# A change to a kernel

A Trainium2 kernel in raw Bass. Each change is traced through the code before it is run; then its result is given, and at the end why.

## The inputs

The reference program's inputs, by name, type and shape:

~~~text
r_bottom_output: float32 [2048, 128]
ids: int32 [2048, 26]
tbl_0: float32 [1250, 128]
tbl_1: float32 [12500, 128]
tbl_2: float32 [1250, 128]
tbl_3: float32 [12500, 128]
tbl_4: float32 [125000, 128]
tbl_5: float32 [1250, 128]
tbl_6: float32 [1000, 128]
tbl_7: float32 [1250, 128]
tbl_8: float32 [12500, 128]
tbl_9: float32 [1250, 128]
tbl_10: float32 [12500, 128]
tbl_11: float32 [12500, 128]
tbl_12: float32 [1250, 128]
tbl_13: float32 [12500, 128]
tbl_14: float32 [1000, 128]
tbl_15: float32 [12500, 128]
tbl_16: float32 [12500, 128]
tbl_17: float32 [1000, 128]
tbl_18: float32 [1250, 128]
tbl_19: float32 [1250, 128]
tbl_20: float32 [1000, 128]
tbl_21: float32 [1000, 128]
tbl_22: float32 [1250, 128]
tbl_23: float32 [1250, 128]
tbl_24: float32 [1250, 128]
tbl_25: float32 [1250, 128]
W_top1: float32 [479, 512]
b_top1: float32 [512]
W_top2: float32 [512, 256]
b_top2: float32 [256]
W_top3: float32 [256, 1]
~~~

## The kernel

This version passes the check below. Lines that stand in the diff are not repeated here, as marked.

~~~python
import concourse.bass as bass
import numpy as np
from concourse import mybir
from contextlib import ExitStack
P = 128
BATCH = 2048
TILES = BATCH // P
D = 128
TABLES = 26
SLOTS = TABLES + 1
PAD = 32
NG = SLOTS - 1
HALF = SLOTS // 2
PAIRS = SLOTS * (SLOTS - 1) // 2
# ... lines 15 to 40 stand in the diff
def folded_pairs():
    out = []
    for e in range(HALF, HALF + PAIRS):
        r, c = e // NG, e % NG
        if c >= HALF - r:
            out.append((HALF - r, c + 1))
        else:
            out.append((HALF + r, HALF + 1 + r + c))
    return out
def build(nc, table, rows_in, hot_ids, hot_tables, bottom_t, w1, b1, w2, row_vecs, out):
# ... lines 51 to 61 stand in the diff
        def ps(name, shape, dt=fp32):
            return ctx.enter_context(nc.psum_tensor(name, shape, dt))
# ... lines 64 to 80 stand in the diff
        fill_mask = sb("fill_mask", [P, HALF - 1, HALF - 1])
        ZT = [sb(f"ZT{s}", [P, len(CHUNKS), 2, P]) for s in range(2)]
        w1_sb = sb("w1_sb", [P, len(CHUNKS) + 1, N1])
        w2_sb = sb("w2_sb", [P, C1, N2])
        b1_sb = sb("b1_sb", [P, C1])
        vec_sb = sb("vec_sb", [P, 2, N2])
# ... lines 87 to 106 stand in the diff
        mask_ones = sem("mask_ones")
        mask_ready = sem("mask_ready")
        rows_counted = sem("rows_counted")
        rows_wide = sem("rows_wide")
        pads_zero = sem("pads_zero")
        part0 = sem("part0")
        part1 = sem("part1")
        rest = sem("rest")
# ... lines 115 to 122 stand in the diff
        z_ready = sem("z_ready")
        folded_high = sem("folded_high")
        folded_all = sem("folded_all")
        zt_full = sem("zt_full")
        zt_moved = sem("zt_moved")
        h1_full = sem("h1_full")
        h1_moved = sem("h1_moved")
        h2_full = sem("h2_full")
        h2_moved = sem("h2_moved")
        prod_done = sem("prod_done")
        y_out = sem("y_out")
        block = ctx.enter_context(nc.Block())
# ... lines 135 to 175 stand in the diff
        @block.gpsimd
        def _(pool):
            pool.memset(ident[:], 0.0).then_inc(ident_zero, 1)
            pool.wait_ge(ident_zero, 1)
            pool.affine_select(out=ident[:], in_=ident[:], compare_op=ALU.not_equal, fill=1.0, base=0,
                               pattern=[[-1, P]], channel_multiplier=1).then_inc(ident_ready, 1)
            pool.iota(row_number[:], pattern=[[ROWS, HC_MAX]], base=0, channel_multiplier=1
                      ).then_inc(rows_counted, 1)
            pool.memset(fill_mask[:], 1.0).then_inc(mask_ones, 1)
            pool.wait_ge(mask_ones, 1)
            pool.affine_select(out=fill_mask[:], in_=fill_mask[:], compare_op=ALU.is_ge, fill=0.0,
# ... lines 187 to 346 stand in the diff
                dve.wait_ge(folded_high, t + 1)
                first = PAD * (HALF - 1) + HALF + 1 + PAD + 1
                low = Z[:].rearrange("p g f -> p (g f)")[:, first:first + (PAD + 1) * (HALF - 1)]
                dve.copy_predicated(folded[:, 1:HALF, 0:HALF - 1], fill_mask[:].bitcast(i32),
# ... lines 351 to 510 stand in the diff
    from concourse import mybir as _mybir
    from concourse.bass_utils import run_bass_kernel_spmd as _run
    tables = [_np.asarray(inputs[f"tbl_{f}"]) for f in range(TABLES)]
    hot, rest = pick([t.shape[0] for t in tables])
    ids = _np.asarray(inputs["ids"])
# ... lines 516 to 534 stand in the diff
        "b1": _np.asarray(inputs["b_top1"]).reshape(C1, P).T,
# ... lines 536 to 542 stand in the diff
        a = _np.ascontiguousarray(a)
        arrays[f"in_{name}_dram"] = a
        dram[name] = nc.dram_tensor(f"in_{name}_dram", a.shape, _mybir.dt.from_np(a.dtype), kind="ExternalInput").ap()
    out = nc.dram_tensor("out_0_dram", (P, TILES), _mybir.dt.float32, kind="ExternalOutput").ap()
    build(nc, dram["table"], dram["rows"], dram["hot_ids"], [dram[f"hot{u}"] for u in range(HOT)],
          dram["bottom_t"], dram["w1"], dram["b1"], dram["w2"], dram["vecs"], out)
    r = _run(nc, [arrays], core_ids=[0])
    return _np.asarray(r.results[0]["out_0_dram"]).reshape(BATCH, 1)
~~~

## The check

Each version is built for the chip and then run in the instruction-level simulator with its race detector on. The run must end, and the outputs must be finite and agree with the reference within bounds. A version can fail by a data race, a semaphore race, a deadlock, NaN or inf, wrong values, a read of memory that it has not written, or a refusal by the build. The simulator fills memory that was never written with NaN and refuses most reads of bytes that still belong to an earlier tile. The race detector takes semaphore waits and drains, with what follows from them, as order. Queue order serves between TensorE's matmuls and transposes, except in the row-tile case below; on another engine it does not order a compute instruction's write after an earlier compute instruction's read, whatever the distance. It also counts as data races, when nothing orders them, two engines on one PSUM bank and 32-partition quadrant, reads included; two matmuls from different row tiles of one tiling mode into one bank and quadrant; and two Pool instructions in which different Q7 cores both read or both write the same 16 partitions, the cores being counted from each operand's start partition. A wait on an engine's compute instruction covers its earlier compute instructions. Most reads of SBUF or PSUM bytes last written under another tensor's name are refused, padding included.

## Change 1, to the kernel above

~~~diff
--- before.py
+++ after.py
@@ -15,26 +15,41 @@
 N1, N2 = 512, 256
 C1 = N1 // P
 PARTS = 3
-HOT = 6
-GATHERED = TABLES - HOT
+ALWAYS = 16
+SOMETIMES = 4
+HOT = TABLES - ALWAYS
+HOT_BASE = HOT - SOMETIMES
 FOUR = 4
-UNITS = GATHERED // FOUR
 BLOCKS = P // PAD
-BOTTOM_SLOT = GATHERED
-HOT_SLOT = GATHERED + 1
+TILE_COLUMNS = BLOCKS * (1 + ALWAYS // FOUR)
+BOTTOM_SLOT = ALWAYS + SOMETIMES
 ROWS = 125
-RING = 10
-QUAD = 4
-WIDE = QUAD * P
-HALF_WIDE = WIDE // 2
-STAGES = 3
+RING = 7
+XTILES = 4
+WIDE = 2 * P
+STAGES = 4
+PIECES = 4
 GROUPS_PER_BANK = 16
 CHUNKS = [min(P, PAIRS - P * c) for c in range(-(-PAIRS // P))]
+GROUPS = TILES // 2
+HOTS = [HOT_BASE, HOT, HOT, HOT_BASE, HOT, HOT, HOT_BASE, HOT]
+FIRST = [sum(HOTS[:n]) for n in range(GROUPS + 1)]
+LOOKUPS = [(n, u) for n in range(GROUPS) for u in range(HOTS[n])]
+UNITS = []
+for _t in range(TILES):
+    if HOTS[_t // 2] == HOT_BASE:
+        UNITS.append((_t, None))
+    UNITS += [(_t, _j) for _j in range(BLOCKS)]
+UNITS_OF = {b: [n for n, (t, j) in enumerate(UNITS) if BLOCKS * t + (j or 0) == b] for b in range(TILES * BLOCKS)}
+JOBS = [(2 * m, 2 * m + 1) for m in range(GROUPS - 1)] + [(TILES - 2,), (TILES - 1,)]
+JOB_OF = {t: (g, tiles.index(t)) for g, tiles in enumerate(JOBS) for t in tiles}
+def hot_slot(u):
+    return BOTTOM_SLOT + 1 + u if u < HOT_BASE else ALWAYS + u - HOT_BASE
 def pick(rows):
     order = sorted(range(TABLES), key=lambda f: (rows[f], f))
-    return sorted(order[:HOT], key=lambda f: (rows[f], f)), sorted(order[HOT:])
+    return order[:HOT], sorted(order[HOT:])
 def features(hot, gathered):
-    return [1 + f for f in gathered] + [0] + [1 + f for f in hot]
+    return [1 + f for f in gathered + hot[HOT_BASE:]] + [0] + [1 + f for f in hot[:HOT_BASE]]
 def pair_row(a, b):
     f, g = min(a, b), max(a, b)
     return f * SLOTS - f * (f + 1) // 2 + g - f - 1
@@ -51,11 +66,12 @@
     fp32, bf16, i16, i32 = mybir.dt.float32, mybir.dt.bfloat16, mybir.dt.int16, mybir.dt.int32
     ALU = mybir.AluOpType
     ACT = mybir.ActivationFunctionType
-    HC = [t.shape[0] // ROWS for t in hot_tables]
+    HC = [t.shape[1] // D for t in hot_tables]
     HC_MAX = max(HC)
-    assert all(ROWS * c == t.shape[0] for c, t in zip(HC, hot_tables))
-    QUADS = TILES // QUAD
-    COLUMNS = TILES * UNITS * BLOCKS
+    PIECE = [(0, c // 2, c) for c in HC]
+    PIECE_MAX = max(max(b - a, c - b) for a, b, c in PIECE)
+    PRODUCTS = [[PARTS * sum(HC[:u]) for u in range(h + 1)] for h in HOTS]
+    SLICES = PIECES * BLOCKS * 2
     with ExitStack() as ctx:
         def sb(name, shape, dt=fp32):
             return ctx.enter_context(nc.sbuf_tensor(name, shape, dt))
@@ -64,17 +80,16 @@
         def sem(name):
             return ctx.enter_context(nc.semaphore(name))
         ident = sb("ident", [P, P])
-        rows_sb = sb("rows_sb", [P, COLUMNS + UNITS * BLOCKS], i32)
-        idx = rows_sb[:, 0:COLUMNS]
+        rows_sb = sb("rows_sb", [P, (TILES + 1) * TILE_COLUMNS], i32)
+        idx = rows_sb[:, 0:TILES * TILE_COLUMNS]
         X = sb("X", [P, RING, BLOCKS, D])
-        XT = [sb(f"XT{s}", [P, P, PAD]) for s in range(2)]
-        ids_wide = [sb(f"ids_wide{s}", [ROWS, HOT, WIDE], i16) for s in range(2)]
+        XT = sb("XT", [P, XTILES, P, SLOTS])
+        ids_wide = sb("ids_wide", [ROWS, HOT, WIDE], i16)
         row_number = sb("row_number", [P, HC_MAX], i16)
-        row_wide = sb("row_wide", [P, HC_MAX, HALF_WIDE], i16)
-        stage = [sb(f"stage{s}", [ROWS, HC_MAX * D]) for s in range(STAGES)]
+        row_wide = sb("row_wide", [P, HC_MAX, WIDE], i16)
+        stage = [sb(f"stage{s}", [ROWS, PIECE_MAX * D]) for s in range(STAGES)]
         tab = [sb(f"tab{u}", [ROWS, PARTS, HC[u] * D], bf16) for u in range(HOT)]
         onehot = [sb(f"onehot{s}", [ROWS, HC_MAX, WIDE], bf16) for s in range(2)]
-        hotT = [sb(f"hotT{s}", [P, HOT, WIDE]) for s in range(2)]
         bottomT = sb("bottomT", [P, TILES, P])
         Z = sb("Z", [P, NG, PAD])
         folded = sb("folded", [P, HALF + 1, NG])
@@ -87,20 +102,21 @@
         h1T = sb("h1T", [P, C1, 2 * P])
         h2 = sb("h2", [P, N2])
         y = sb("y", [P, TILES])
-        xt_ps = [ps(f"xt_ps{b}", [P, P, FOUR]) for b in range(2)]
+        xt_ps = [ps(f"xt_ps{b}", [P, 512]) for b in range(2)]
         gram_ps = ps("gram_ps", [P, 2, 512])
-        hot_ps = ps("hot_ps", [P, WIDE])
-        zt_ps = ps("zt_ps", [P, 512])
-        h1_ps = ps("h1_ps", [P, 2, 2 * P])
-        h2_ps = ps("h2_ps", [P, 512])
+        hot_ps = [ps(f"hot_ps{b}", [P, 512]) for b in range(2)]
+        zh_ps = ps("zh_ps", [P, 512])
+        h1_ps = ps("h1_ps", [P, 512])
         rows_loaded = sem("rows_loaded")
         idx_ready = sem("idx_ready")
         gathered = [sem(f"gathered{g}") for g in range(RING)]
-        hot_ids_in = [sem(f"hot_ids_in{s}") for s in range(2)]
+        ids_low_in = sem("ids_low_in")
+        ids_high_in = sem("ids_high_in")
         stage_in = [sem(f"stage_in{s}") for s in range(STAGES)]
         bottom_in = sem("bottom_in")
         w1_in = sem("w1_in")
         w2_in = sem("w2_in")
+        b1_in = sem("b1_in")
         vecs_in = sem("vecs_in")
         ident_zero = sem("ident_zero")
         ident_ready = sem("ident_ready")
@@ -115,8 +131,8 @@
         part2 = sem("part2")
         onehot_ready = sem("onehot_ready")
         hot_full = sem("hot_full")
-        hot_moved = sem("hot_moved")
-        placed = sem("placed")
+        hot_placed = sem("hot_placed")
+        bottom_placed = sem("bottom_placed")
         xt_full = sem("xt_full")
         xt_moved = [sem(f"xt_moved{b}") for b in range(2)]
         gram_full = sem("gram_full")
@@ -135,41 +151,59 @@
         def wait(eng, s, value):
             if value > 0:
                 eng.wait_ge(s, value)
-        def moved_before(b, n):
-            return (n + 1 - b) // 2
-        def lookups_ended(t):
-            n, tt = t // QUAD + 1, t % QUAD
-            if n == QUADS:
-                return {}
-            return {at: HOT * n + u for at, u in ((1, 0), (3, 1)) if tt == 0} | {
-                at: HOT * n + u for at, u in ((1, 2),) if tt == 1} | {
-                at: HOT * n + u for at, u in ((0, 3), (2, 4)) if tt == 2} | {
-                at: HOT * n + u for at, u in ((1, 5),) if tt == 3}
+        def zt_bank(t):
+            return zh_ps if t < TILES - 1 else xt_ps[0]
+        def h1_bank(g, c):
+            if g < len(JOBS) - 1:
+                return h1_ps[:, 2 * P * (c % 2):2 * P * (c % 2) + P * len(JOBS[g])]
+            return (h1_ps, xt_ps[1], hot_ps[0], hot_ps[1])[c][:, 0:P]
+        def ended(b):
+            n = b // (2 * BLOCKS) + 1
+            if n == GROUPS:
+                return []
+            per_block = PIECES * (b % (2 * BLOCKS))
+            low = PRODUCTS[n][-1] * per_block // SLICES
+            high = PRODUCTS[n][-1] * (per_block + PIECES) // SLICES
+            return [FIRST[n] + u for u in range(HOTS[n]) if low < PRODUCTS[n][u + 1] <= high]
         @block.sync
         def _(sp):
-            def load_hot_ids(n):
-                wait(sp, onehot_ready, 2 * HOT * (n - 1))
-                sp.dma_start(ids_wide[n % 2][:], hot_ids[n:n + 1, :, :].to_broadcast([ROWS, HOT, WIDE])
-                             ).then_inc(hot_ids_in[n % 2], 16)
-            def load_table(u):
-                wait(sp, part2, u - STAGES + 1)
-                sp.dma_start(stage[u % STAGES][:, 0:HC[u] * D].rearrange("p (c d) -> p c d", d=D),
-                             hot_tables[u].rearrange("(c p) d -> p c d", p=ROWS)).then_inc(stage_in[u % STAGES], 16)
+            LOW = HOT // 2
+            def load_low_ids(n):
+                if n > 0:
+                    sp.wait_ge(onehot_ready, FIRST[n - 1] + LOW)
+                sp.dma_start(ids_wide[:, 0:LOW, :], hot_ids[n:n + 1, 0:LOW, :].to_broadcast([ROWS, LOW, WIDE])
+                             ).then_inc(ids_low_in, 16)
+            def load_high_ids(n):
+                wait(sp, onehot_ready, FIRST[n])
+                sp.dma_start(ids_wide[:, LOW:HOTS[n], :],
+                             hot_ids[n:n + 1, LOW:HOTS[n], :].to_broadcast([ROWS, HOTS[n] - LOW, WIDE])
+                             ).then_inc(ids_high_in, 16)
+            def load_piece(q):
+                u, h = q // 2, q % 2
+                begin, end = PIECE[u][h], PIECE[u][h + 1]
+                wait(sp, part2, q - STAGES + 1)
+                sp.dma_start(stage[q % STAGES][:, 0:D * (end - begin)], hot_tables[u][:, D * begin:D * end]
+                             ).then_inc(stage_in[q % STAGES], 16)
             sp.dma_start(rows_sb[:], rows_in).then_inc(rows_loaded, 16)
-            load_table(0)
-            load_hot_ids(0)
-            load_table(1)
-            load_table(2)
+            load_piece(0)
+            load_low_ids(0)
+            for q in range(1, STAGES):
+                load_piece(q)
+            load_high_ids(0)
+            for q in range(STAGES, 2 * HOT_BASE):
+                load_piece(q)
+            sp.dma_start(b1_sb[:], b1).then_inc(b1_in, 16)
             sp.dma_start(bottomT[:], bottom_t).then_inc(bottom_in, 16)
-            load_table(3)
-            load_table(4)
-            load_table(5)
+            load_low_ids(1)
+            for q in range(2 * HOT_BASE, 2 * HOT):
+                load_piece(q)
+            load_high_ids(1)
             sp.dma_start(w1_sb[:], w1).then_inc(w1_in, 16)
             sp.dma_start(w2_sb[:], w2).then_inc(w2_in, 16)
-            sp.dma_start(b1_sb[:], b1).then_inc(vecs_in, 16)
             sp.dma_start(vec_sb[:], row_vecs.to_broadcast([P, 2, N2])).then_inc(vecs_in, 16)
-            for n in range(1, QUADS):
-                load_hot_ids(n)
+            for n in range(2, GROUPS):
+                load_low_ids(n)
+                load_high_ids(n)
             sp.wait_ge(prod_done, TILES)
             sp.dma_start(out, y[:]).then_inc(y_out, 16)
             sp.wait_ge(y_out, 16)
@@ -187,160 +221,173 @@
                                base=HALF - 2, pattern=[[-1, HALF - 1], [-1, HALF - 1]], channel_multiplier=0
                                ).then_inc(mask_ready, 1)
             pool.wait_ge(idx_ready, 1)
-            for n in range(TILES * UNITS):
+            for n, (t, j) in enumerate(UNITS):
                 wait(pool, xt_full, n - RING + 1)
-                for j in range(BLOCKS):
-                    column = BLOCKS * n + j
-                    pool.indirect_dma_start(X[:, n % RING, j, :], None, table,
+                for k in range(FOUR):
+                    column = TILE_COLUMNS * t + (k if j is None else BLOCKS + FOUR * j + k)
+                    pool.indirect_dma_start(X[:, n % RING, k, :], None, table,
                                             bass.IndirectOffsetOnAxis(idx[:, column:column + 1], 0)
                                             ).then_inc(gathered[n % RING], 16)
         @block.tensor
         def _(pe):
-            def transposes(t, k):
-                n = UNITS * t + k
-                if t == TILES:
-                    return
-                pe.wait_ge(gathered[n % RING], 16 * BLOCKS * (n // RING + 1))
-                wait(pe, xt_moved[n % 2], moved_before(n % 2, n))
-                for j in range(BLOCKS):
-                    mm = pe.transpose(xt_ps[n % 2][:, PAD * j:PAD * (j + 1), :].rearrange("d s f -> d (s f)"),
-                                      X[:, n % RING, j, :], ident[:])
+            def transposes(n):
+                pe.wait_ge(gathered[n % RING], 16 * FOUR * (n // RING + 1))
+                wait(pe, xt_moved[n % 2], n // 2)
+                for k in range(FOUR):
+                    mm = pe.transpose(xt_ps[n % 2][:, P * k:P * (k + 1)], X[:, n % RING, k, :], ident[:])
                 mm.then_inc(xt_full, 1)
-            def gram(t, j):
-                if j == 0:
-                    pe.wait_ge(xt_moved[0], moved_before(0, UNITS * (t + 1)))
-                    pe.wait_ge(xt_moved[1], moved_before(1, UNITS * (t + 1)))
-                    pe.wait_ge(placed, 2 * (t + 1))
-                    wait(pe, z_ready, t)
-                for pos in range(PAD * j, PAD * (j + 1)):
+            def gram(b, piece):
+                t, j = b // BLOCKS, b % BLOCKS
+                if piece == 0:
+                    for n in UNITS_OF[b]:
+                        pe.wait_ge(xt_moved[n % 2], n // 2 + 1)
+                    if j == 0:
+                        pe.wait_ge(hot_placed, FIRST[t // 2 + 1])
+                        pe.wait_ge(bottom_placed, t + 1)
+                        wait(pe, z_ready, t)
+                count = PAD // PIECES
+                for pos in range(PAD * j + count * piece, PAD * j + count * (piece + 1)):
                     group, q = pos // 4, pos % 4
                     at = NG * (group % GROUPS_PER_BANK)
-                    mm = pe.matmul(gram_ps[PAD * q:PAD * (q + 1), group // GROUPS_PER_BANK, at:at + NG],
-                                   XT[t % 2][:, pos, :], XT[t % 2][:, pos, 1:SLOTS], start=True, stop=True)
-                mm.then_inc(gram_full, 1)
-            def half_lookup(half):
-                i = half // 2
-                u = i % HOT
-                first = half % 2 == 0
-                if first:
-                    pe.wait_ge(onehot_ready, 2 * (i + 1))
-                    wait(pe, hot_moved, i)
-                chunks = range(HC[u] // 2) if first else range(HC[u] // 2, HC[u])
-                for c in chunks:
-                    for part in range(PARTS):
-                        mm = pe.matmul(hot_ps[:], tab[u][:, part, D * c:D * (c + 1)], onehot[i % 2][:, c, :],
-                                       start=(c == 0 and part == 0), stop=(c == HC[u] - 1 and part == PARTS - 1))
-                if not first:
-                    mm.then_inc(hot_full, 1)
+                    mm = pe.matmul(gram_ps[PAD * q:PAD * q + SLOTS, group // GROUPS_PER_BANK, at:at + NG],
+                                   XT[:, t % XTILES, pos, :], XT[:, t % XTILES, pos, 1:SLOTS], start=True, stop=True)
+                if piece == PIECES - 1:
+                    mm.then_inc(gram_full, 1)
+            def lookups(n, begin, end):
+                for at in range(begin, end):
+                    u = sum(1 for p in PRODUCTS[n][1:] if p <= at)
+                    i = FIRST[n] + u
+                    c, part = (at - PRODUCTS[n][u]) // PARTS, (at - PRODUCTS[n][u]) % PARTS
+                    if at == PRODUCTS[n][u]:
+                        if n < 2:
+                            pe.wait_ge(part0, 2 * (u + 1))
+                            pe.wait_ge(part1, 2 * (u + 1))
+                            pe.wait_ge(part2, 2 * (u + 1))
+                        pe.wait_ge(onehot_ready, i + 1)
+                        wait(pe, hot_placed, i - 1)
+                    mm = pe.matmul(hot_ps[i % 2][:, 0:WIDE], tab[u][:, part, D * c:D * (c + 1)], onehot[i % 2][:, c, :],
+                                   start=(c == 0 and part == 0), stop=(c == HC[u] - 1 and part == PARTS - 1))
+                    if at + 1 == PRODUCTS[n][u + 1]:
+                        mm.then_inc(hot_full, 1)
+            def lookup_slice(b, s):
+                n = b // (2 * BLOCKS) + 1
+                if n < GROUPS:
+                    k = PIECES * (b % (2 * BLOCKS)) + s
+                    lookups(n, PRODUCTS[n][-1] * k // SLICES, PRODUCTS[n][-1] * (k + 1) // SLICES)
             def z_transposes(t):
                 pe.wait_ge(folded_all, t + 1)
-                wait(pe, zt_moved, t)
+                if t < TILES - 1:
+                    wait(pe, zt_moved, t)
+                    wait(pe, h2_moved, t - 1 if t % 2 == 1 else t - 2)
+                else:
+                    pe.wait_ge(xt_moved[0], (len(UNITS) + 1) // 2)
                 pairs = folded[:].rearrange("p r c -> p (r c)")[:, HALF:HALF + PAIRS]
                 for c, k in enumerate(CHUNKS):
-                    mm = pe.transpose(zt_ps[0:k, P * c:P * (c + 1)], pairs[:, P * c:P * c + k], ident[:])
+                    mm = pe.transpose(zt_bank(t)[0:k, P * c:P * (c + 1)], pairs[:, P * c:P * c + k], ident[:])
                 mm.then_inc(zt_full, 1)
-            def layer1(m, c):
+            def layer1(g, c):
+                tiles = JOBS[g]
+                count = len(tiles)
                 if c == 0:
-                    pe.wait_ge(w1_in, 16)
-                    pe.wait_ge(zt_moved, 2 * m + 2)
-                if c % 2 == 0:
-                    wait(pe, h1_moved, C1 * m + c)
-                pe.matmul(h1_ps[:, c % 2, :], w1_sb[:, len(CHUNKS), P * c:P * (c + 1)],
-                          bottomT[:, 2 * m:2 * m + 2, :], start=True, stop=False)
+                    if g == 0:
+                        pe.wait_ge(w1_in, 16)
+                    pe.wait_ge(zt_moved, tiles[-1] + 1)
+                if g == len(JOBS) - 1:
+                    pe.wait_ge(h1_moved, C1 * g)
+                    pe.wait_ge(xt_moved[1], len(UNITS) // 2)
+                    pe.wait_ge(hot_placed, len(LOOKUPS))
+                elif c % 2 == 0:
+                    wait(pe, h1_moved, C1 * g + c)
+                pe.matmul(h1_bank(g, c), w1_sb[:, len(CHUNKS), P * c:P * (c + 1)],
+                          bottomT[:, tiles[0]:tiles[0] + count, :], start=True, stop=False)
                 for j, k in enumerate(CHUNKS):
-                    mm = pe.matmul(h1_ps[:, c % 2, :], w1_sb[0:k, j, P * c:P * (c + 1)], ZT[m % 2][0:k, j, :, :],
-                                   start=False, stop=(j == len(CHUNKS) - 1))
+                    mm = pe.matmul(h1_bank(g, c), w1_sb[0:k, j, P * c:P * (c + 1)],
+                                   ZT[g % 2][0:k, j, 0:count, :], start=False, stop=(j == len(CHUNKS) - 1))
                 mm.then_inc(h1_full, 1)
             def layer2(t):
+                g, at = JOB_OF[t]
                 if t == 0:
                     pe.wait_ge(w2_in, 16)
-                pe.wait_ge(h1_moved, C1 * (t // 2 + 1))
                 wait(pe, h2_moved, t)
+                pe.wait_ge(zt_moved, min(2 * (t // 2) + 3, TILES - 1))
                 for c in range(C1):
-                    mm = pe.matmul(h2_ps[:, 0:N2], h1T[:, c, P * (t % 2):P * (t % 2 + 1)], w2_sb[:, c, :],
+                    pe.wait_ge(h1_moved, C1 * g + c + 1)
+                    mm = pe.matmul(zh_ps[:, 0:N2], h1T[:, c, P * at:P * (at + 1)], w2_sb[:, c, :],
                                    start=(c == 0), stop=(c == C1 - 1))
                 mm.then_inc(h2_full, 1)
-            def step(t):
-                n, tt = t // QUAD + 1, t % QUAD
-                begin, count = ((0, 4), (4, 3), (7, 3), (10, 2))[tt]
-                def lookups(at):
-                    if n < QUADS and at < count:
-                        half_lookup(2 * HOT * n + begin + at)
-                def mlp(at):
-                    m = t // 2 - 1
-                    if m < 0:
-                        return
-                    if t % 2 == 0:
-                        layer1(m, at)
-                    elif at == 0:
-                        layer1(m, 3)
-                    else:
-                        layer2(2 * m + at - 1)
-                transposes(t + 1, 0)
-                gram(t, 0)
-                lookups(0)
-                if t > 0:
+            def mlp(t, j):
+                g = t // 2 - 1
+                if j == 1 and t > 0:
                     z_transposes(t - 1)
-                gram(t, 1)
-                transposes(t + 1, 1)
-                mlp(0)
-                gram(t, 2)
-                transposes(t + 1, 2)
-                lookups(1)
-                gram(t, 3)
-                transposes(t + 1, 3)
-                mlp(1)
-                lookups(2)
-                mlp(2)
-                lookups(3)
-                transposes(t + 1, 4)
+                if t == TILES - 1 and j >= 2:
+                    layer1(len(JOBS) - 2, 2 * (j - 2))
+                    layer1(len(JOBS) - 2, 2 * (j - 2) + 1)
+                if g >= 0:
+                    if t % 2 == 0 and j >= 2:
+                        layer1(g, j - 2)
+                    if t % 2 == 1 and j < 2:
+                        layer1(g, j + 2)
+                    if t % 2 == 1 and j >= 2:
+                        layer2(2 * g + j - 2)
+            def step(b):
+                for n in UNITS_OF.get(b + 1, []):
+                    transposes(n)
+                for s in range(PIECES):
+                    lookup_slice(b, s)
+                    gram(b, s)
+                mlp(b // BLOCKS, b % BLOCKS)
             pe.wait_ge(ident_ready, 1)
-            pe.wait_ge(pads_zero, 3)
-            for u in range(HOT):
-                pe.wait_ge(part0, u + 1)
-                pe.wait_ge(part1, u + 1)
-                pe.wait_ge(part2, u + 1)
-                half_lookup(2 * u)
-                half_lookup(2 * u + 1)
-                if u < UNITS:
-                    transposes(0, u)
+            pe.wait_ge(pads_zero, 2)
+            for u in range(HOT_BASE):
+                lookups(0, PRODUCTS[0][u], PRODUCTS[0][u + 1])
+                if u == 3:
+                    for n in UNITS_OF[0]:
+                        transposes(n)
             pe.wait_ge(bottom_in, 16)
-            for t in range(TILES):
-                step(t)
+            for b in range(TILES * BLOCKS):
+                step(b)
             z_transposes(TILES - 1)
+            layer2(TILES - 2)
             for c in range(C1):
-                layer1(TILES // 2 - 1, c)
-            layer2(TILES - 2)
+                layer1(len(JOBS) - 1, c)
             layer2(TILES - 1)
-        def move_xt(eng, copy, t, k):
-            n = UNITS * t + k
+        def move_xt(eng, copy, n):
+            t, j = UNITS[n]
             b = n % 2
             eng.wait_ge(xt_full, n + 1)
-            wait(eng, gram_full, BLOCKS * (t - 1))
-            copy(XT[t % 2][:, :, FOUR * k:FOUR * (k + 1)], xt_ps[b][:]).then_inc(xt_moved[b], 1)
+            if j is None:
+                wait(eng, gram_full, BLOCKS * (t - XTILES + 1))
+                copy(XT[:, t % XTILES, :, ALWAYS:ALWAYS + SOMETIMES],
+                     xt_ps[b][:].rearrange("d (s f) -> d s f", f=FOUR)).then_inc(xt_moved[b], 1)
+            else:
+                wait(eng, gram_full, BLOCKS * (t - XTILES) + j + 1)
+                copy(XT[:, t % XTILES, PAD * j:PAD * (j + 1), 0:ALWAYS].rearrange("d s (k f) -> d s k f", f=FOUR),
+                     xt_ps[b][:].rearrange("d (k s f) -> d s k f", s=PAD, f=FOUR)).then_inc(xt_moved[b], 1)
         @block.vector
         def _(dve):
-            def move(t, k):
-                if t < TILES and (UNITS * t + k) % 2 == 1:
-                    move_xt(dve, nc.vector.tensor_copy, t, k)
+            def moves(b):
+                for n in UNITS_OF.get(b, []):
+                    if n % 2 == 1:
+                        move_xt(dve, nc.vector.tensor_copy, n)
             def one_hot(i):
-                n, u = i // HOT, i % HOT
-                if n == QUADS:
+                if i >= len(LOOKUPS):
                     return
+                n, u = LOOKUPS[i]
                 if u == 0:
-                    dve.wait_ge(hot_ids_in[n % 2], 16 * (n // 2 + 1))
+                    dve.wait_ge(ids_low_in, 16 * (n + 1))
+                if u == HOT // 2:
+                    dve.wait_ge(ids_high_in, 16 * (n + 1))
                 wait(dve, hot_full, i - 1)
-                for h in range(2):
-                    part = slice(HALF_WIDE * h, HALF_WIDE * (h + 1))
-                    dve.tensor_tensor(onehot[i % 2][:, 0:HC[u], part],
-                                      ids_wide[n % 2][:, u:u + 1, part].to_broadcast([ROWS, HC[u], HALF_WIDE]),
-                                      row_wide[0:ROWS, 0:HC[u], :], ALU.is_equal).then_inc(onehot_ready, 1)
-            def z_blocks(t):
+                dve.tensor_tensor(onehot[i % 2][:, 0:HC[u], :],
+                                  ids_wide[:, u:u + 1, :].to_broadcast([ROWS, HC[u], WIDE]),
+                                  row_wide[0:ROWS, 0:HC[u], :], ALU.is_equal).then_inc(onehot_ready, 1)
+            def z_transpose(t):
                 dve.wait_ge(gram_full, BLOCKS * (t + 1))
                 wait(dve, folded_all, t)
                 dve.transpose(Z[:].rearrange("p g (b m) -> p g b m", b=2),
                               gram_ps[:, :, 0:NG * GROUPS_PER_BANK].rearrange("p b (m g) -> p g b m", g=NG)
                               ).then_inc(z_ready, 1)
+            def fold(t):
                 dve.wait_ge(z_ready, t + 1)
                 wait(dve, zt_full, t)
                 dve.tensor_copy(folded[:], Z[:, :, HALF::-1].rearrange("p g f -> p f g")).then_inc(folded_high, 1)
@@ -351,160 +398,161 @@
                                     low.rearrange("p (r c) -> p r c", c=PAD + 1)[:, :, 0:HALF - 1]
                                     ).then_inc(folded_all, 1)
             def move_zt(t):
-                m = t // 2
+                g, at = JOB_OF[t]
                 dve.wait_ge(zt_full, t + 1)
-                wait(dve, h1_full, C1 * (m - 1))
-                dve.tensor_copy(ZT[m % 2][:, :, t % 2, :],
-                                zt_ps[:, 0:len(CHUNKS) * P].rearrange("p (c s) -> p c s", s=P)).then_inc(zt_moved, 1)
+                wait(dve, h1_full, C1 * (g - 1))
+                dve.tensor_copy(ZT[g % 2][:, :, at, :],
+                                zt_bank(t)[:, 0:len(CHUNKS) * P].rearrange("p (c s) -> p c s", s=P)).then_inc(zt_moved, 1)
             def layer3(t):
+                if t == 0:
+                    dve.wait_ge(vecs_in, 16)
                 dve.wait_ge(h2_full, t + 1)
                 wait(dve, prod_done, t)
-                dve.tensor_tensor(h2[:], h2_ps[:, 0:N2], vec_sb[:, 0, :], ALU.add).then_inc(h2_moved, 1)
+                dve.tensor_tensor(h2[:], zh_ps[:, 0:N2], vec_sb[:, 0, :], ALU.add).then_inc(h2_moved, 1)
                 dve.wait_ge(h2_moved, t + 1)
                 dve.scalar_tensor_tensor(h2[:], h2[:], 0.0, vec_sb[:, 1, :], ALU.max, ALU.mult,
                                          accum_out=y[:, t:t + 1]).then_inc(prod_done, 1)
-            def after_lookup(t, at):
-                ended = lookups_ended(t)
-                if at in ended:
-                    one_hot(ended[at] + 2)
-            def split_rest(u):
-                dve.wait_ge(part0, u + 1)
-                dve.tensor_tensor(stage[u % STAGES][:, 0:HC[u] * D], stage[u % STAGES][:, 0:HC[u] * D],
-                                  tab[u][:, 0, :], ALU.subtract).then_inc(rest, 1)
-            def split_last(u):
-                dve.wait_ge(part1, u + 1)
-                dve.tensor_tensor(tab[u][:, 2, :], stage[u % STAGES][:, 0:HC[u] * D], tab[u][:, 1, :],
+            def split_rest(q):
+                u, h = q // 2, q % 2
+                at = slice(D * PIECE[u][h], D * PIECE[u][h + 1])
+                part = stage[q % STAGES][:, 0:at.stop - at.start]
+                dve.wait_ge(part0, q + 1)
+                dve.tensor_tensor(part, part, tab[u][:, 0, at], ALU.subtract).then_inc(rest, 1)
+            def split_last(q):
+                u, h = q // 2, q % 2
+                at = slice(D * PIECE[u][h], D * PIECE[u][h + 1])
+                dve.wait_ge(part1, q + 1)
+                dve.tensor_tensor(tab[u][:, 2, at], stage[q % STAGES][:, 0:at.stop - at.start], tab[u][:, 1, at],
                                   ALU.subtract).then_inc(part2, 1)
-            def step(t):
-                move(t + 1, 0)
-                after_lookup(t, 0)
-                if t > 0:
+            def step(b):
+                t, j = b // BLOCKS, b % BLOCKS
+                if j == 0 and t > 0:
+                    z_transpose(t - 1)
+                if j == 2 and t > 0:
                     move_zt(t - 1)
-                move(t + 1, 1)
-                move(t + 1, 2)
-                after_lookup(t, 1)
-                z_blocks(t)
-                move(t + 1, 3)
-                if t % 2 == 1 and t > 1:
+                moves(b + 1)
+                for i in ended(b):
+                    one_hot(i + 2)
+                if j == 0 and t > 0:
+                    fold(t - 1)
+                if b < SOMETIMES:
+                    u = HOT_BASE + b
+                    split_rest(2 * u)
+                    split_rest(2 * u + 1)
+                    split_last(2 * u)
+                    split_last(2 * u + 1)
+                if t >= 3 and t % 2 == 1 and j == 3:
                     layer3(t - 3)
-                after_lookup(t, 2)
-                if t % 2 == 1 and t > 1:
-                    layer3(t - 2)
-                after_lookup(t, 3)
-                move(t + 1, 4)
+                if t >= 4 and t % 2 == 0 and j == 0:
+                    layer3(t - 3)
             dve.wait_ge(rows_loaded, 16)
             chunks = idx.rearrange("p (t c) -> p t c", t=TILES)
-            starts = rows_sb[:, COLUMNS:].rearrange("p (t c) -> p t c", t=1)
-            dve.tensor_tensor(chunks, chunks, starts.to_broadcast([P, TILES, UNITS * BLOCKS]), ALU.add
+            starts = rows_sb[:, TILES * TILE_COLUMNS:].rearrange("p (t c) -> p t c", t=1)
+            dve.tensor_tensor(chunks, chunks, starts.to_broadcast([P, TILES, TILE_COLUMNS]), ALU.add
                               ).then_inc(idx_ready, 1)
-            for s in range(2):
-                dve.memset(XT[s][:, :, SLOTS:PAD], 0.0).then_inc(pads_zero, 1)
-            dve.memset(zt_ps[:], 0.0).then_inc(pads_zero, 1)
+            dve.memset(gram_ps[:], 0.0).then_inc(pads_zero, 1)
+            dve.memset(zh_ps[:], 0.0).then_inc(pads_zero, 1)
             dve.wait_ge(rows_counted, 1)
             dve.tensor_copy(row_wide[:], row_number[:].rearrange("p (c o) -> p c o", o=1
-                                                                 ).to_broadcast([P, HC_MAX, HALF_WIDE])
+                                                                 ).to_broadcast([P, HC_MAX, WIDE])
                             ).then_inc(rows_wide, 1)
             dve.wait_ge(rows_wide, 1)
             split_rest(0)
-            split_rest(1)
             one_hot(0)
-            split_last(0)
-            one_hot(1)
-            split_rest(2)
-            split_last(1)
-            split_last(2)
-            for u in range(3, HOT):
-                split_rest(u)
-                split_last(u)
-                if u == 3:
-                    move(0, 1)
-                one_hot(u - 1)
+            for q in range(2 * HOT_BASE):
+                if q + 1 < 2 * HOT_BASE:
+                    split_rest(q + 1)
+                split_last(q)
+                if q % 2 == 1:
+                    one_hot(q // 2 + 1)
             dve.wait_ge(mask_ready, 1)
-            dve.wait_ge(vecs_in, 32)
-            move(0, 3)
-            one_hot(HOT - 1)
-            one_hot(HOT)
-            one_hot(HOT + 1)
-            for t in range(TILES):
-                step(t)
+            moves(0)
+            one_hot(HOT_BASE + 1)
+            for b in range(TILES * BLOCKS):
+                step(b)
+            z_transpose(TILES - 1)
+            fold(TILES - 1)
+            layer3(TILES - 3)
             move_zt(TILES - 1)
             layer3(TILES - 2)
             layer3(TILES - 1)
         @block.scalar
         def _(act):
-            def move(t, k):
-                if t < TILES and (UNITS * t + k) % 2 == 0:
-                    move_xt(act, nc.scalar.copy, t, k)
-            def keep_hot(i):
-                n, u = i // HOT, i % HOT
+            def moves(b):
+                for n in UNITS_OF.get(b, []):
+                    if n % 2 == 0:
+                        move_xt(act, nc.scalar.copy, n)
+            def place_hot(i):
+                n, u = LOOKUPS[i]
+                at = 2 * n % XTILES
                 act.wait_ge(hot_full, i + 1)
-                wait(act, placed, 2 * QUAD * (n - 1))
-                act.copy(hotT[n % 2][:, u, :], hot_ps[:]).then_inc(hot_moved, 1)
-            def place(t):
+                wait(act, gram_full, 2 * BLOCKS * (n - 1))
+                act.copy(XT[:, at:at + 2, :, hot_slot(u)], hot_ps[i % 2][:, 0:WIDE].rearrange("d (t s) -> d t s", t=2)
+                         ).then_inc(hot_placed, 1)
+            def place_bottom(t):
                 if t == TILES:
                     return
-                wait(act, gram_full, BLOCKS * (t - 1))
-                act.copy(XT[t % 2][:, :, BOTTOM_SLOT].rearrange("d (g q) -> d g q", q=4),
-                         bottomT[:, t, :].rearrange("d (q g) -> d g q", q=4)).then_inc(placed, 1)
-                act.wait_ge(hot_moved, HOT * (t // QUAD + 1))
-                act.copy(XT[t % 2][:, :, HOT_SLOT:SLOTS],
-                         hotT[t // QUAD % 2][:, :, P * (t % QUAD):P * (t % QUAD + 1)].rearrange("d u s -> d s u")
-                         ).then_inc(placed, 1)
-            def relu_h1(m, c_from):
-                act.wait_ge(h1_full, C1 * m + c_from + 2)
-                wait(act, h2_full, 2 * m)
-                for c in range(c_from, c_from + 2):
-                    act.activation(h1T[:, c, :], h1_ps[:, c % 2, :], ACT.Relu,
-                                   bias=b1_sb[:, c:c + 1]).then_inc(h1_moved, 1)
-            def after_lookup(t, at):
-                ended = lookups_ended(t)
-                if at in ended:
-                    keep_hot(ended[at])
-            def split_first(u):
-                act.wait_ge(stage_in[u % STAGES], 16 * (u // STAGES + 1))
-                act.copy(tab[u][:, 0, :], stage[u % STAGES][:, 0:HC[u] * D]).then_inc(part0, 1)
-            def split_second(u):
-                act.wait_ge(rest, u + 1)
-                act.copy(tab[u][:, 1, :], stage[u % STAGES][:, 0:HC[u] * D]).then_inc(part1, 1)
-            def step(t):
-                move(t + 1, 0)
-                after_lookup(t, 0)
-                move(t + 1, 1)
-                if t % 2 == 1 and t > 1:
-                    relu_h1(t // 2 - 1, 2)
-                move(t + 1, 2)
-                after_lookup(t, 1)
-                move(t + 1, 3)
-                if t % 2 == 0 and t > 0:
-                    relu_h1(t // 2 - 1, 0)
-                after_lookup(t, 2)
-                place(t + 1)
-                after_lookup(t, 3)
-                move(t + 1, 4)
+                wait(act, gram_full, BLOCKS * (t - XTILES + 1))
+                act.copy(XT[:, t % XTILES, :, BOTTOM_SLOT].rearrange("d (g q) -> d g q", q=4),
+                         bottomT[:, t, :].rearrange("d (q g) -> d g q", q=4)).then_inc(bottom_placed, 1)
+            def relu(g, c):
+                tiles = JOBS[g]
+                act.wait_ge(h1_full, C1 * g + (c + 1 if g == len(JOBS) - 1 else c - c % 2 + 2))
+                if c == 0:
+                    wait(act, h2_full, tiles[0])
+                act.activation(h1T[:, c, 0:P * len(tiles)], h1_bank(g, c), ACT.Relu,
+                               bias=b1_sb[:, c:c + 1]).then_inc(h1_moved, 1)
+            def split_first(q):
+                u, h = q // 2, q % 2
+                at = slice(D * PIECE[u][h], D * PIECE[u][h + 1])
+                act.wait_ge(stage_in[q % STAGES], 16 * (q // STAGES + 1))
+                act.copy(tab[u][:, 0, at], stage[q % STAGES][:, 0:at.stop - at.start]).then_inc(part0, 1)
+            def split_second(q):
+                u, h = q // 2, q % 2
+                at = slice(D * PIECE[u][h], D * PIECE[u][h + 1])
+                act.wait_ge(rest, q + 1)
+                act.copy(tab[u][:, 1, at], stage[q % STAGES][:, 0:at.stop - at.start]).then_inc(part1, 1)
+            def relus(t, j):
+                g = t // 2 - 1
+                if g >= 0 and t % 2 == 1 and j == 0:
+                    relu(g, 0)
+                    relu(g, 1)
+                if g >= 0 and t % 2 == 1 and j == 2:
+                    relu(g, 2)
+                    relu(g, 3)
+            def step(b):
+                t, j = b // BLOCKS, b % BLOCKS
+                relus(t, j)
+                moves(b + 1)
+                for i in ended(b):
+                    place_hot(i)
+                if j == 2:
+                    place_bottom(t + 1)
+                if b < SOMETIMES:
+                    u = HOT_BASE + b
+                    split_first(2 * u)
+                    split_first(2 * u + 1)
+                    split_second(2 * u)
+                    split_second(2 * u + 1)
+                if t == TILES - 1 and j >= 2:
+                    relu(len(JOBS) - 2, 2 * (j - 2))
+                    relu(len(JOBS) - 2, 2 * (j - 2) + 1)
             split_first(0)
-            split_first(1)
-            split_second(0)
-            split_first(2)
-            split_second(1)
-            split_second(2)
-            for u in range(3, HOT):
-                split_first(u)
-                split_second(u)
-                keep_hot(u - 3)
-                if u == 3:
-                    move(0, 0)
-            keep_hot(3)
-            move(0, 2)
-            keep_hot(4)
-            move(0, 4)
-            keep_hot(5)
+            for q in range(2 * HOT_BASE):
+                if q + 1 < 2 * HOT_BASE:
+                    split_first(q + 1)
+                split_second(q)
+                if q % 2 == 1 and q > 2:
+                    place_hot(q // 2 - 1)
+            moves(0)
+            place_hot(HOT_BASE - 1)
             act.wait_ge(bottom_in, 16)
-            act.wait_ge(vecs_in, 32)
-            place(0)
-            for t in range(TILES):
-                step(t)
-            relu_h1(TILES // 2 - 1, 0)
-            relu_h1(TILES // 2 - 1, 2)
+            act.wait_ge(b1_in, 16)
+            place_bottom(0)
+            for b in range(TILES * BLOCKS):
+                step(b)
+            for c in range(C1):
+                relu(len(JOBS) - 1, c)
 def kernel(**inputs):
     import numpy as _np
     import concourse.bacc as _bacc
@@ -516,19 +564,23 @@
     pos = _np.arange(P)
     lane = PAD * (pos % 4) + pos // 4
     sample = lane[None, :] * TILES + _np.arange(TILES)[:, None]
-    starts = _np.cumsum([0] + [tables[f].shape[0] for f in rest])[:-1].astype(_np.int32)
-    placed = ids[sample][:, :, rest].reshape(TILES, BLOCKS, PAD, UNITS, FOUR)
-    placed = placed.transpose(2, 4, 0, 3, 1).reshape(P, TILES * UNITS * BLOCKS)
-    starts = _np.broadcast_to(starts.reshape(1, UNITS, FOUR, 1).transpose(0, 2, 1, 3), (PAD, FOUR, UNITS, BLOCKS))
-    starts = starts.reshape(P, UNITS * BLOCKS)
-    hot_ids = ids[sample][:, :, hot].reshape(TILES // QUAD, WIDE, HOT).transpose(0, 2, 1).astype(_np.int16)
+    listed = rest + hot[HOT_BASE:]
+    starts = _np.cumsum([0] + [tables[f].shape[0] for f in listed])[:-1].astype(_np.int32)
+    wanted = ids[sample][:, :, listed].reshape(TILES, BLOCKS, PAD, TILE_COLUMNS // BLOCKS, FOUR)
+    always = wanted[:, :, :, :-1].transpose(2, 4, 0, 1, 3).reshape(P, TILES, ALWAYS)
+    extra = wanted[:, :, :, -1].transpose(2, 3, 0, 1).reshape(P, TILES, BLOCKS)
+    columns = _np.concatenate([extra, always], axis=2).reshape(P, TILES * TILE_COLUMNS)
+    lists = starts.reshape(TILE_COLUMNS // BLOCKS, FOUR).T
+    lists = _np.concatenate([_np.repeat(lists[:, -1:], BLOCKS, axis=1), _np.tile(lists[:, :-1], (1, BLOCKS))], axis=1)
+    starts = _np.tile(lists, (PAD, 1))
+    hot_ids = ids[sample][:, :, hot].reshape(GROUPS, WIDE, HOT).transpose(0, 2, 1).astype(_np.int16)
     feature = features(hot, rest)
     pairs = [pair_row(feature[a], feature[b]) for a, b in folded_pairs()]
     order = pairs + [0] * (P * len(CHUNKS) - PAIRS) + [PAIRS + d for d in range(D)]
     w1 = _np.asarray(inputs["W_top1"])[order].reshape(len(CHUNKS) + 1, P, N1).transpose(1, 0, 2)
     host = {
-        "table": _np.concatenate([tables[f] for f in rest], axis=0),
-        "rows": _np.concatenate([placed, starts], axis=1),
+        "table": _np.concatenate([tables[f] for f in listed], axis=0),
+        "rows": _np.concatenate([columns, starts], axis=1),
         "hot_ids": hot_ids,
         "bottom_t": _np.asarray(inputs["r_bottom_output"]).reshape(P, TILES, D).transpose(2, 1, 0),
         "w1": w1,
@@ -536,7 +588,8 @@
         "w2": _np.asarray(inputs["W_top2"]).reshape(C1, P, N2).transpose(1, 0, 2),
         "vecs": _np.stack([_np.asarray(inputs["b_top2"]), _np.asarray(inputs["W_top3"])[:, 0]])[None],
     }
-    host |= {f"hot{u}": tables[f] for u, f in enumerate(hot)}
+    host |= {f"hot{u}": tables[f].reshape(-1, ROWS, D).transpose(1, 0, 2).reshape(ROWS, -1)
+             for u, f in enumerate(hot)}
     nc = _bacc.Bacc("TRN2", target_bir_lowering=False, num_devices=1)
     arrays, dram = {}, {}
     for name, a in host.items():
~~~

### Trace

1. The diff, hunk by hunk.
 - Constants: ten hot tables (six or ten per group), RING 7, STAGES 4, lists UNITS, JOBS, LOOKUPS.
 - Buffers: one `XT` with four tile slots, one `ids_wide`, half-table `stage` pieces, `hotT` dropped. `xt_ps`, `hot_ps`, `zh_ps` and `h1_ps` are re-cut, and `h2_ps` is merged into `zh_ps`.
 - Semaphores: `ids_low_in`, `ids_high_in`, `b1_in`, `hot_placed`, `bottom_placed`.
 - Sync: piecewise loads. Pool: gathers by UNITS.
 - Tensor: sliced lookups and gram pieces, and MLP work driven by JOBS.
 - Vector and Scalar: steps per block `b`. Host: matching layouts.

2. PSUM. `xt_ps` takes 2 banks, `gram_ps` 2, `hot_ps` 2, `zh_ps` 1, `h1_ps` 1, which is 8 of 8. The SBUF total needs the HC values and is not formed here. `XT` takes 4·128·27·4 = 55296 bytes per partition.

3. Is PSUM read where nothing wrote? Gram writes 27 rows per quadrant, and `z_transpose` reads all 32. `dve.memset(gram_ps[:], 0.0)` supplies rows 27 to 31, and `pe.wait_ge(pads_zero, 2)` orders it. In `zh_ps`, chunk 2 has 351 − 256 = 95 rows. Rows 95 to 127 of columns 256 to 383 stay zero from the memset, because `layer2` writes only `zh_ps[:, 0:N2]`, that is columns 0 to 255. For t = 15 the bank is `xt_ps[0]`, already filled by transposes. Each of these reads has a writer under its own name.

4. Does a start flag break another group? The Trainium skill's PSUM page says that a first matmul clears the bits of a whole bank over the quadrants written. A lookup sum is interleaved with grams and MLP work, but it owns its `hot_ps[i % 2]` bank, and consecutive sums run one after another. `layer1` and `layer2` groups are issued without a break in their bank. Nothing is cleared mid-sum.

5. `hot_ps` and `XT` reuse. Lookup i waits `hot_placed` for i − 1, so entry i − 2 of the same bank has been copied out. `place_hot` for group n waits `gram_full` 8(n − 1). For n = 2 that is 8, the grams of tiles 0 and 1, whose slots 0 and 1 are overwritten. `place_bottom(t)` waits 4(t − 3), so tile t − 4 is finished. `move_xt` for block j waits 4(t − 4) + j + 1, which covers the same positions of the earlier tile. These close.

6. `ids_wide` reuse. `load_low_ids(1)` waits `onehot_ready` for 0 + 5, the five low rows of group 0. `load_high_ids(1)` waits FIRST[1] = 6, after row 5 was read. For n = 2 the low load waits 6 + 5 = 11 and the high load waits 16. Vector waits 16(n + 1) on each semaphore. Can a later load mix its counts in? The next low load waits on one-hots that come after the present wait, so no.

7. Jobs by hand. GROUPS = 8, so `JOBS = [(2 * m, 2 * m + 1) for m in range(GROUPS - 1)] + ...` gives jobs 0 to 6 as pairs up to (12, 13), job 7 = (14,) and job 8 = (15,). First trip: at t = 2, g = 0, so j = 2 issues `layer1(0, 0)` and j = 3 issues `layer1(0, 1)`. At t = 3, j = 0 issues `layer1(0, 2)`, waiting `h1_moved` 2. Scalar's `relus(3, 0)` provides that, with `h1_full` 2 already reached and `wait(act, h2_full, 0)` empty. Then j = 2 and j = 3 issue `layer2(0)` and `layer2(1)`.

8. Middle trip, g = 3 at t = 8 and 9. `layer1(3, 0)` waits `h1_moved` 12, met by job 2's activations at t = 7. At t = 9, `relu(3, 0)` waits `h2_full` 6, which needs `layer2(5)`, issued at t = 7, j = 3. `layer1(3, 2)` waits 14, met by those two activations. This trip closes because the previous job's `layer2` calls precede the present job's third `layer1`.

9. Does the same order hold for the extra job at the end? Block t = 15 is special: `if t == TILES - 1 and j >= 2:` issues `layer1(len(JOBS) - 2, 2 * (j - 2))` and its successor, so job 7 has calls 0 and 1 at j = 2, and 2 and 3 at j = 3. Those lines stand before `layer2(2 * g + j - 2)`, with g = 15//2 − 1 = 6. The Tensor order is therefore:
 - j = 0: `layer1(6, 2)`; j = 1: `z_transposes(14)`, `layer1(6, 3)`;
 - j = 2: `layer1(7, 0)`, `layer1(7, 1)`, `layer2(12)`;
 - j = 3: `layer1(7, 2)`, `layer1(7, 3)`, `layer2(13)`.

10. Waits of j = 2. `layer1(7, 0)` waits `zt_moved` 15 and `h1_moved` 28. Vector moves tile 14 at t = 15, j = 2, and Scalar's `relus(15, 2)` finishes job 6, whose `h1_full` is 28 after `layer1(6, 3)`. The Tensor engine then issues `layer2(12)`. `h2_full` reaches 13 once it completes.

11. Waits of j = 3. `layer1(7, 2)` takes the branch `elif c % 2 == 0: wait(pe, h1_moved, C1 * g + c)`, since g = 7 is not 8. The value is 4·7 + 2 = 30. Jobs 0 to 6 give 28 increments, so the two missing ones must come from `relu(7, 0)` and `relu(7, 1)`. Scalar issues them at t = 15, j = 2.

12. What does `relu(7, 0)` wait for? First `h1_full` 28 + 2 = 30, met by `layer1(7, 1)`. Then, at c == 0, `wait(act, h2_full, tiles[0])` with `tiles = JOBS[7] = (14,)`, so `h2_full` must reach 14. That semaphore rises only in `layer2`, once per tile, so 14 needs `layer2(13)`. `layer2(13)` stands behind `layer1(7, 2)` on the Tensor queue, which waits for `relu(7, 0)`.

13. Can anything break the circle? `h1_moved` is raised only in `relu`, and `h2_full` only in `layer2`. The Tensor reorder window pulls weight loads ahead, while matmuls keep program order by the skill's TensorE page, so `layer2(13)` cannot pass a blocked wait. Scalar is held at `relu(7, 0)`, Tensor at `layer1(7, 2)`. Sync then never reaches `prod_done` 16. Is the call order perhaps different for job 7? The printed `mlp` has the special block before the `layer2` line, so no.

14. Remaining places, briefly. After the tail's `z_transposes(15)`, `layer1(8, c)` uses four banks, each guarded by `h1_moved`, `xt_moved[1]`, `hot_placed` or `h1_full`. These lines are never reached.

15. Weighing. The circle between `layer1(7, 2)`, `relu(7, 0)` and `layer2(13)` follows from fixed counts and occurs on every schedule. No earlier race or unwritten read was found in the handoffs traced. The forecast is a run that stops during tile 15 with Tensor and Scalar waiting on each other.

Verdict before the run: it deadlocks (chance of passing: 3 in 100).

### Result

The version deadlocked.

~~~text
DeadlockException: Deadlock detected!
simulate(): machine quiescent with 41 timeline(s) still parked — deadlock:
  core 0 I-125: parked on SemWait { wait: SyncWait { sync_type: semaphore, id: 148, ant_name: Some("prod_done"), wait_mode: sem_ge_imm, wait_value: Some(16), wait_reg: None }, receive_overhead_ns: 0 }
  core 0 I-5972: parked on SemWait { wait: SyncWait { sync_type: semaphore, id: 145, ant_name: Some("h1_moved"), wait_mode: sem_ge_imm, wait_value: Some(30), wait_reg: None }, receive_overhead_ns: 29 }
  core 0 I-6613: parked on SemWait { wait: SyncWait { sync_type: semaphore, id: 146, ant_name: Some("h2_full"), wait_mode: sem_ge_imm, wait_value: Some(14), wait_reg: None }, receive_overhead_ns: 11 }
  core 0 I-7090: parked on SemWait { wait: SyncWait { sync_type: semaphore, id: 146, ant_name: Some("h2_full"), wait_mode: sem_ge_imm, wait_value: Some(14), wait_reg: None }, receive_overhead_ns: 8 }
[cut]
~~~

## Trying a fix

Step 12 found this circle. `h1_moved` 30 is `layer1(7, 2)`; one `h2_full` 14 is `relu(7, 0)`, the other Vector's tail `layer3(13)`; `prod_done` 16 is Sync. The rest is cut. Tile 15's `layer2` calls must precede its `layer1` pair, as steady jobs have it.

~~~diff
--- before.py
+++ after.py
@@ -320,7 +320,4 @@
                 if j == 1 and t > 0:
                     z_transposes(t - 1)
-                if t == TILES - 1 and j >= 2:
-                    layer1(len(JOBS) - 2, 2 * (j - 2))
-                    layer1(len(JOBS) - 2, 2 * (j - 2) + 1)
                 if g >= 0:
                     if t % 2 == 0 and j >= 2:
@@ -330,4 +327,7 @@
                     if t % 2 == 1 and j >= 2:
                         layer2(2 * g + j - 2)
+                if t == TILES - 1 and j >= 2:
+                    layer1(len(JOBS) - 2, 2 * (j - 2))
+                    layer1(len(JOBS) - 2, 2 * (j - 2) + 1)
             def step(b):
                 for n in UNITS_OF.get(b + 1, []):
~~~

`layer2(13)` now needs `h1_moved` 28, `zt_moved` 15 and `h2_moved` 13; the last comes from `layer3(12)` after `layer2(12)`. None needs job 7. `relu(7, 0)` then sees `h2_full` 14 and, with `relu(7, 1)`, supplies `h1_moved` 30. The tail closes by count: `layer3(13)` releases `layer2(14)`, and job 8 waits `h1_moved` 32. No buffer or count changes. The remaining risk is a race or wrong value that the stop had hidden. Chance of passing: 88 in 100.

The patched version passed the check.

The pass confirms that the reordered calls break the circle and that the tail, which the stop had hidden, completes; the patched version was not run on a chip. The patch cures the fault and adds no wait. With the waits left as they are, only `layer2(13)` had to come before `layer1(7, 2)`; the circle does not require `layer2(12)` to come before `layer1(7, 0)`, so the "must" above is stricter than needed for block j = 2. It gives up only the place of two `layer1` calls ahead of one `layer2` in each of blocks j = 2 and j = 3; the job split stays. No other place needs mending.

## Why change 1 failed

The rule is that an instruction may not wait for one queued behind it on its own engine, through another engine or not; it comes from the code and the message. The old kernel had `wait(act, h2_full, 2 * m)` too, but its tail issued the last job after `step(15)` had issued `layer2(12)` and `layer2(13)`. The Trainium skill's debugging-hangs page lists unsatisfiable semaphore waits as a cause of hangs, so a chip would likely hang too; not run.

The trace in hindsight. The forecast was right, and by the real cause. Steps 9 to 12 decided it, and they hold; Sync was left waiting as step 13 expected.

The trace did not name Vector's wait in the tail, `layer3(13)`, which follows from the circle and is not part of it. Of the four semaphores that step 14 lists, `layer1(8, c)` itself waits on `h1_moved`, `xt_moved[1]` and `hot_placed`; `h1_full` is what `relu(8, c)` waits on before it reads a bank.

The stop left the tail of step 14 unexercised in the failing version. The patched version has the same tail calls and ran clean. The SBUF total was not formed in step 2; the run shows only that the build accepted the buffers.

To carry over. When a batch of work is split into smaller jobs and issued earlier, recount each buffer-reuse wait against the new issue order: here the wait counted a reader queued behind the very instruction that needed the writer's result.
